# Retiming of the per-couple transpose, split and spread schedule in the step plan

A Trainium2 kernel in raw Bass, reviewed for correctness before it was run.

## The reference

~~~python
import numpy as np
import jax
import jax.numpy as jnp
def _softmax(x, axis=-1):
    return jax.nn.softmax(x, axis=axis)
def _gelu(x):
    return jax.nn.gelu(x, approximate=True)
def _silu(x):
    return jax.nn.silu(x)
def _sigmoid(x):
    return jax.nn.sigmoid(x)
def _layernorm(x, axis=-1, eps=1e-05):
    m = jnp.mean(x, axis=axis, keepdims=True)
    v = jnp.var(x, axis=axis, keepdims=True)
    return (x - m) / jnp.sqrt(v + eps)
def _scatter_add(tgt, idx, src, axis=0):
    return tgt.at[idx].add(src)
def _segment_sum(src, seg, n):
    return jax.ops.segment_sum(src, seg, n)
kernel_name = 'mk_dlrm_tower_d1_rec_r8_eac613'
def setup_inputs(seed: int=0):
    np.random.seed(seed)
    _w = jnp.asarray
    def _rec_inputs():
        import jax
        import jax.numpy as jnp
        _tk = jax.random.key(seed)
        dense_ctx = jax.random.normal(jax.random.fold_in(_tk, 190), (512, 16), jnp.float32)
        ids = jnp.stack([jax.random.randint(jax.random.fold_in(_tk, 200 + f), (512,), 0, v, jnp.int32) for f, v in enumerate([1000, 1000, 1000, 1250, 12500, 1000, 1250, 125000, 12500, 1250, 1250, 1250, 1250, 12500, 1000, 125000, 125000, 1250, 1000, 1250, 12500, 12500, 12500, 1250, 1250, 1000, 12500, 1250, 1250, 1000, 1250, 1250])], axis=1)
        tbl_0 = 0.05 * jax.random.normal(jax.random.fold_in(_tk, 500 + 0), (1000, 64), jnp.float32)
        tbl_1 = 0.05 * jax.random.normal(jax.random.fold_in(_tk, 500 + 1), (1000, 64), jnp.float32)
        tbl_2 = 0.05 * jax.random.normal(jax.random.fold_in(_tk, 500 + 2), (1000, 64), jnp.float32)
        tbl_3 = 0.05 * jax.random.normal(jax.random.fold_in(_tk, 500 + 3), (1250, 64), jnp.float32)
        tbl_4 = 0.05 * jax.random.normal(jax.random.fold_in(_tk, 500 + 4), (12500, 64), jnp.float32)
        tbl_5 = 0.05 * jax.random.normal(jax.random.fold_in(_tk, 500 + 5), (1000, 64), jnp.float32)
        tbl_6 = 0.05 * jax.random.normal(jax.random.fold_in(_tk, 500 + 6), (1250, 64), jnp.float32)
        tbl_7 = 0.05 * jax.random.normal(jax.random.fold_in(_tk, 500 + 7), (125000, 64), jnp.float32)
        tbl_8 = 0.05 * jax.random.normal(jax.random.fold_in(_tk, 500 + 8), (12500, 64), jnp.float32)
        tbl_9 = 0.05 * jax.random.normal(jax.random.fold_in(_tk, 500 + 9), (1250, 64), jnp.float32)
        tbl_10 = 0.05 * jax.random.normal(jax.random.fold_in(_tk, 500 + 10), (1250, 64), jnp.float32)
        tbl_11 = 0.05 * jax.random.normal(jax.random.fold_in(_tk, 500 + 11), (1250, 64), jnp.float32)
        tbl_12 = 0.05 * jax.random.normal(jax.random.fold_in(_tk, 500 + 12), (1250, 64), jnp.float32)
        tbl_13 = 0.05 * jax.random.normal(jax.random.fold_in(_tk, 500 + 13), (12500, 64), jnp.float32)
        tbl_14 = 0.05 * jax.random.normal(jax.random.fold_in(_tk, 500 + 14), (1000, 64), jnp.float32)
        tbl_15 = 0.05 * jax.random.normal(jax.random.fold_in(_tk, 500 + 15), (125000, 64), jnp.float32)
        tbl_16 = 0.05 * jax.random.normal(jax.random.fold_in(_tk, 500 + 16), (125000, 64), jnp.float32)
        tbl_17 = 0.05 * jax.random.normal(jax.random.fold_in(_tk, 500 + 17), (1250, 64), jnp.float32)
        tbl_18 = 0.05 * jax.random.normal(jax.random.fold_in(_tk, 500 + 18), (1000, 64), jnp.float32)
        tbl_19 = 0.05 * jax.random.normal(jax.random.fold_in(_tk, 500 + 19), (1250, 64), jnp.float32)
        tbl_20 = 0.05 * jax.random.normal(jax.random.fold_in(_tk, 500 + 20), (12500, 64), jnp.float32)
        tbl_21 = 0.05 * jax.random.normal(jax.random.fold_in(_tk, 500 + 21), (12500, 64), jnp.float32)
        tbl_22 = 0.05 * jax.random.normal(jax.random.fold_in(_tk, 500 + 22), (12500, 64), jnp.float32)
        tbl_23 = 0.05 * jax.random.normal(jax.random.fold_in(_tk, 500 + 23), (1250, 64), jnp.float32)
        tbl_24 = 0.05 * jax.random.normal(jax.random.fold_in(_tk, 500 + 24), (1250, 64), jnp.float32)
        tbl_25 = 0.05 * jax.random.normal(jax.random.fold_in(_tk, 500 + 25), (1000, 64), jnp.float32)
        tbl_26 = 0.05 * jax.random.normal(jax.random.fold_in(_tk, 500 + 26), (12500, 64), jnp.float32)
        tbl_27 = 0.05 * jax.random.normal(jax.random.fold_in(_tk, 500 + 27), (1250, 64), jnp.float32)
        tbl_28 = 0.05 * jax.random.normal(jax.random.fold_in(_tk, 500 + 28), (1250, 64), jnp.float32)
        tbl_29 = 0.05 * jax.random.normal(jax.random.fold_in(_tk, 500 + 29), (1000, 64), jnp.float32)
        tbl_30 = 0.05 * jax.random.normal(jax.random.fold_in(_tk, 500 + 30), (1250, 64), jnp.float32)
        tbl_31 = 0.05 * jax.random.normal(jax.random.fold_in(_tk, 500 + 31), (1250, 64), jnp.float32)
        _rk = jax.random.fold_in(_tk, 7)
        W_top1 = 0.0606339 * jax.random.normal(jax.random.fold_in(_tk, 801), (272, 512), jnp.float32)
        W_top2 = 0.0441942 * jax.random.normal(jax.random.fold_in(_tk, 802), (512, 256), jnp.float32)
        W_top3 = 0.0625 * jax.random.normal(jax.random.fold_in(_tk, 803), (256, 1), jnp.float32)
        b_top1 = jnp.zeros((512,), jnp.float32)
        b_top2 = jnp.zeros((256,), jnp.float32)
        return (dense_ctx, ids, tbl_0, tbl_1, tbl_2, tbl_3, tbl_4, tbl_5, tbl_6, tbl_7, tbl_8, tbl_9, tbl_10, tbl_11, tbl_12, tbl_13, tbl_14, tbl_15, tbl_16, tbl_17, tbl_18, tbl_19, tbl_20, tbl_21, tbl_22, tbl_23, tbl_24, tbl_25, tbl_26, tbl_27, tbl_28, tbl_29, tbl_30, tbl_31, W_top1, b_top1, W_top2, b_top2, W_top3)
    dense_ctx, ids, tbl_0, tbl_1, tbl_2, tbl_3, tbl_4, tbl_5, tbl_6, tbl_7, tbl_8, tbl_9, tbl_10, tbl_11, tbl_12, tbl_13, tbl_14, tbl_15, tbl_16, tbl_17, tbl_18, tbl_19, tbl_20, tbl_21, tbl_22, tbl_23, tbl_24, tbl_25, tbl_26, tbl_27, tbl_28, tbl_29, tbl_30, tbl_31, W_top1, b_top1, W_top2, b_top2, W_top3 = _rec_inputs()
    def _L0_rec_setup():
        import jax, jax.numpy as jnp
        import numpy as np
        EMB_DIM = 64
        NUM_FIELDS = 32
        NUM_PAIRS = NUM_FIELDS * (NUM_FIELDS - 1) // 2
        D1 = 256
        BATCH = 256
        key = jax.random.key(seed)
        k1, k2, k3 = jax.random.split(key, 3)
        feat_emb = jax.random.normal(k1, (BATCH, NUM_FIELDS, EMB_DIM), dtype=jnp.float32)
        lim_k = float(np.sqrt(6.0 / (EMB_DIM + EMB_DIM)))
        kernel = jax.random.uniform(k2, (EMB_DIM, NUM_PAIRS, EMB_DIM), minval=-lim_k, maxval=lim_k, dtype=jnp.float32)
        lim_w = float(np.sqrt(6.0 / (NUM_PAIRS + D1)))
        W = jax.random.uniform(k3, (D1, NUM_PAIRS), minval=-lim_w, maxval=lim_w, dtype=jnp.float32)
        b = jnp.zeros((D1,), dtype=jnp.float32)
        return {'feat_emb': feat_emb, 'kernel': kernel, 'W': W, 'b': b}
    _L0_rec_all = _L0_rec_setup()
    _L0_rec_in = {k: v for k, v in _L0_rec_all.items() if k in ('kernel', 'W', 'b')}
    del _L0_rec_all
    return {'dense_ctx': dense_ctx, 'ids': ids, 'tbl_0': tbl_0, 'tbl_1': tbl_1, 'tbl_2': tbl_2, 'tbl_3': tbl_3, 'tbl_4': tbl_4, 'tbl_5': tbl_5, 'tbl_6': tbl_6, 'tbl_7': tbl_7, 'tbl_8': tbl_8, 'tbl_9': tbl_9, 'tbl_10': tbl_10, 'tbl_11': tbl_11, 'tbl_12': tbl_12, 'tbl_13': tbl_13, 'tbl_14': tbl_14, 'tbl_15': tbl_15, 'tbl_16': tbl_16, 'tbl_17': tbl_17, 'tbl_18': tbl_18, 'tbl_19': tbl_19, 'tbl_20': tbl_20, 'tbl_21': tbl_21, 'tbl_22': tbl_22, 'tbl_23': tbl_23, 'tbl_24': tbl_24, 'tbl_25': tbl_25, 'tbl_26': tbl_26, 'tbl_27': tbl_27, 'tbl_28': tbl_28, 'tbl_29': tbl_29, 'tbl_30': tbl_30, 'tbl_31': tbl_31, 'W_top1': W_top1, 'b_top1': b_top1, 'W_top2': W_top2, 'b_top2': b_top2, 'W_top3': W_top3, 'L0_rec_kernel': _L0_rec_in['kernel'], 'L0_rec_W': _L0_rec_in['W'], 'L0_rec_b': _L0_rec_in['b']}
def reference(dense_ctx, ids, tbl_0, tbl_1, tbl_2, tbl_3, tbl_4, tbl_5, tbl_6, tbl_7, tbl_8, tbl_9, tbl_10, tbl_11, tbl_12, tbl_13, tbl_14, tbl_15, tbl_16, tbl_17, tbl_18, tbl_19, tbl_20, tbl_21, tbl_22, tbl_23, tbl_24, tbl_25, tbl_26, tbl_27, tbl_28, tbl_29, tbl_30, tbl_31, W_top1, b_top1, W_top2, b_top2, W_top3, L0_rec_kernel, L0_rec_W, L0_rec_b):
    import jax
    import jax.numpy as jnp
    def _L0_rec_ref(feat_emb, kernel, W, b):
        import jax, jax.numpy as jnp
        import numpy as np
        EMB_DIM = 64
        NUM_FIELDS = 32
        NUM_PAIRS = NUM_FIELDS * (NUM_FIELDS - 1) // 2
        D1 = 256
        BATCH = 256
        num_fields = feat_emb.shape[1]
        rows, cols = np.triu_indices(num_fields, k=1)
        p = feat_emb[:, rows, :]
        q = feat_emb[:, cols, :]
        pij = jnp.einsum('bpe,dpe,bpd->bp', p, kernel, q)
        return pij @ W.T + b
    e = jnp.stack([tbl_0[ids[:, 0]], tbl_1[ids[:, 1]], tbl_2[ids[:, 2]], tbl_3[ids[:, 3]], tbl_4[ids[:, 4]], tbl_5[ids[:, 5]], tbl_6[ids[:, 6]], tbl_7[ids[:, 7]], tbl_8[ids[:, 8]], tbl_9[ids[:, 9]], tbl_10[ids[:, 10]], tbl_11[ids[:, 11]], tbl_12[ids[:, 12]], tbl_13[ids[:, 13]], tbl_14[ids[:, 14]], tbl_15[ids[:, 15]], tbl_16[ids[:, 16]], tbl_17[ids[:, 17]], tbl_18[ids[:, 18]], tbl_19[ids[:, 19]], tbl_20[ids[:, 20]], tbl_21[ids[:, 21]], tbl_22[ids[:, 22]], tbl_23[ids[:, 23]], tbl_24[ids[:, 24]], tbl_25[ids[:, 25]], tbl_26[ids[:, 26]], tbl_27[ids[:, 27]], tbl_28[ids[:, 28]], tbl_29[ids[:, 29]], tbl_30[ids[:, 30]], tbl_31[ids[:, 31]]], axis=1)
    z = _L0_rec_ref(e, L0_rec_kernel, L0_rec_W, L0_rec_b)
    z = z.reshape(z.shape[0], -1)
    h = jnp.concatenate([z, dense_ctx], axis=1)
    h = jnp.maximum(h @ W_top1 + b_top1, 0.0)
    h = jnp.maximum(h @ W_top2 + b_top2, 0.0)
    y = h @ W_top3
    return y
_drawn_inputs = setup_inputs
def setup_inputs(seed=0):
    import zlib
    import numpy as np
    out = dict(_drawn_inputs(seed))
    spreads = {'b_top1': (0.0, 0.1), 'b_top2': (0.0, 0.1), 'L0_rec_b': (0.0, 0.1)}
    factors = {'tbl_0': 3.37,
     'tbl_1': 3.376,
     'tbl_2': 3.261,
     'tbl_3': 3.295,
     'tbl_4': 3.389,
     'tbl_5': 3.449,
     'tbl_6': 3.074,
     'tbl_7': 3.337,
     'tbl_8': 3.372,
     'tbl_9': 3.153,
     'tbl_10': 3.337,
     'tbl_11': 3.409,
     'tbl_12': 3.138,
     'tbl_13': 3.322,
     'tbl_14': 3.433,
     'tbl_15': 3.421,
     'tbl_16': 3.602,
     'tbl_17': 3.23,
     'tbl_18': 3.199,
     'tbl_19': 2.995,
     'tbl_20': 3.051,
     'tbl_21': 3.463,
     'tbl_22': 3.704,
     'tbl_23': 2.921,
     'tbl_24': 3.386,
     'tbl_25': 3.027,
     'tbl_26': 3.465,
     'tbl_27': 3.439,
     'tbl_28': 3.572,
     'tbl_29': 3.501,
     'tbl_30': 3.194,
     'tbl_31': 3.471}
    for name, (base, spread) in spreads.items():
        noise = np.random.default_rng([zlib.crc32(name.encode()), seed]).standard_normal(out[name].shape)
        drawn = base * np.exp(spread * noise) if base else spread * noise
        out[name] = jnp.asarray(drawn.astype(out[name].dtype))
    for name, factor in factors.items():
        out[name] = (out[name] * factor).astype(out[name].dtype)
    return out
~~~

## The kernel before

This version passed the check below.

~~~python
from contextlib import ExitStack
import numpy as np
import concourse.bass as bass
from concourse import mybir
F32 = mybir.dt.float32
F32R = mybir.dt.float32r
I32 = mybir.dt.int32
U32 = mybir.dt.uint32
ALU = mybir.AluOpType
ACT = mybir.ActivationFunctionType
P = 128
BATCH = 512
BT = BATCH // P
FIELDS = 32
D = 64
COUPLES = FIELDS // 2
PAIRS = FIELDS * (FIELDS - 1) // 2
D1 = 256
DENSE = 16
H1 = 512
H2 = 256
GROUPS = COUPLES * (COUPLES - 1) // 2
GROUP_COLS = 4 * D
CHUNK_GROUPS = 8
CHUNK_COLS = CHUNK_GROUPS * GROUP_COLS
HALF_COLS = CHUNK_COLS // 2
GROUP_CHUNKS = GROUPS // CHUNK_GROUPS
DIAG = GROUP_CHUNKS
T_SLOTS = 3
PROD_SLOTS = 4
Q_SLOTS = 3
S_SLOTS = 2
R_SLOTS = 3
RAW_SLOTS = 3
HI_SLOTS = 2
STRIP = 32
FILL_TILES = 64
FILLS = 4
def make_plan():
    steps, first = [], {}
    for n in range(COUPLES):
        first[n] = len(steps)
        steps += [("group", m, n) for m in range(n)]
        if n % 2:
            steps.append(("diag", n - 1, n))
    group_step = [k for k, s in enumerate(steps) if s[0] == "group"]
    last_use = {}
    for k, (kind, m, n) in enumerate(steps):
        last_use[n] = k
        if kind == "diag":
            last_use[m] = k
    couples_at = {k: [] for k in range(len(steps))}
    late_couples_at = {k: [] for k in range(len(steps))}
    for n in range(COUPLES):
        at = first[n] if n < 7 else first[n] - 4 if n < 9 else first[n - 1] + 1
        couples_at[at].append(n)
        late_couples_at[at + (1 if at < first[n] else 0)].append(n)
    order = [0, DIAG] + list(range(1, GROUP_CHUNKS))
    chunks_at = {k: [] for k in range(len(steps))}
    for c in order:
        at = 0 if c == DIAG or c < R_SLOTS else group_step[c * CHUNK_GROUPS] - 14
        chunks_at[at].append(c)
    return steps, group_step, last_use, couples_at, late_couples_at, chunks_at, order
STEPS, GROUP_STEP, LAST_USE, COUPLES_AT, LATE_COUPLES_AT, CHUNKS_AT, CHUNK_ORDER = make_plan()
N_STEPS = len(STEPS)
BATCHES = N_STEPS // 2
FILL_BATCHES = FILL_TILES // 4
LAG = 3
def pair_index(i, j):
    return i * FIELDS - i * (i + 1) // 2 + j - i - 1
def chunk_pairs():
    return [pair_index(2 * m + half, 2 * n + jj)
            for kind, m, n in STEPS if kind == "group" for jj in range(2) for half in range(2)]
def diag_pairs():
    return [pair_index(2 * m, 2 * m + 1) for m in range(COUPLES)]
def slot_pairs():
    rows = [PAIRS] * (FILLS * P)
    for k, (kind, m, n) in enumerate(STEPS):
        for jj in range(2):
            tile = 2 * k + jj
            row = tile // FILL_TILES * P + STRIP * (tile % 4) + 2 * (tile % FILL_TILES // 4)
            if kind == "group":
                rows[row] = pair_index(2 * m, 2 * n + jj)
                rows[row + 1] = pair_index(2 * m + 1, 2 * n + jj)
            else:
                c = (m, n)[jj]
                rows[row] = pair_index(2 * c, 2 * c + 1)
    return rows
def build(nc, ids, tables, k_chunks, w_slots, b_pair, w1, b1, w2, b2, w3, dense_t, out):
    with ExitStack() as ctx:
        def sb(name, shape, dt=F32):
            return ctx.enter_context(nc.sbuf_tensor(name, shape, dt))
        def sem(name):
            return ctx.enter_context(nc.semaphore(name))
        ids_sb = sb("ids_sb", [P, FIELDS, BT], I32)
        emb = sb("emb", [P, BT, FIELDS * D])
        et = sb("et", [P, COUPLES, BATCH])
        split = sb("split", [P, S_SLOTS, 2, BATCH], F32R)
        q = sb("q", [P, Q_SLOTS, 2, 2, BATCH], F32R)
        raw = sb("raw", [P, RAW_SLOTS, HALF_COLS])
        khi = sb("khi", [P, HI_SLOTS, HALF_COLS], F32R)
        r = sb("r", [P, R_SLOTS, CHUNK_COLS], F32R)
        rdiag = sb("rdiag", [P, CHUNK_COLS], F32R)
        prod = sb("prod", [P, PROD_SLOTS, 2, BATCH])
        pij = sb("pij", [P, FILLS, BATCH])
        ident = sb("ident", [P, P])
        sel = sb("sel", [P, 2 * STRIP - 2])
        w_sb = sb("w_sb", [P, 2, FILLS * P])
        bp_sb = sb("bp_sb", [P, 2])
        w1_sb = sb("w1_sb", [P, 2, H1])
        w1d_sb = sb("w1d_sb", [DENSE, H1])
        b1_sb = sb("b1_sb", [P, H1 // P])
        w2_sb = sb("w2_sb", [P, H1 // P, H2])
        b2_sb = sb("b2_sb", [P, H2 // P])
        w3_sb = sb("w3_sb", [P, H2 // P])
        dense_sb = sb("dense_sb", [DENSE, BATCH])
        wc = sb("wc", [P, FILLS, H1])
        bc = sb("bc", [P, H1 // P])
        y_sb = sb("y_sb", [1, BATCH])
        h1 = emb[:, 0, :].rearrange("p (m b) -> p m b", b=BATCH)
        h2 = emb[:, 1, 0:2 * BATCH].rearrange("p (m b) -> p m b", b=BATCH)
        ps = ctx.enter_context(nc.psum_tensor("ps", [P, 8, BATCH], F32))
        def t_tile(k):
            s = k % T_SLOTS
            return ps[:, 2 * s:2 * s + 2, :]
        ACC, TP = 6, 7
        H1_BANK = (4, 5, 0, 1)
        H2_BANK = (2, 3)
        ids_loaded = sem("ids_loaded")
        weights_loaded = sem("weights_loaded")
        mlp_loaded = sem("mlp_loaded")
        gathered = [sem(f"gathered{m}") for m in range(COUPLES)]
        raw_loaded = [sem(f"raw_loaded{s}") for s in range(RAW_SLOTS)]
        r_spread = [sem(f"r_spread{s}") for s in range(R_SLOTS)]
        diag_spread = sem("diag_spread")
        q_spread = [sem(f"q_spread{s}") for s in range(Q_SLOTS)]
        consts_zeroed = sem("consts_zeroed")
        ident_ready = sem("ident_ready")
        sel_ready = sem("sel_ready")
        wc_summed = sem("wc_summed")
        wc_ready = sem("wc_ready")
        bc_summed = sem("bc_summed")
        bc_ready = sem("bc_ready")
        transposed = sem("transposed")
        et_ready = sem("et_ready")
        q_hi_ready = sem("q_hi_ready")
        q_lo_ready = sem("q_lo_ready")
        k_hi_ready = sem("k_hi_ready")
        k_lo_ready = sem("k_lo_ready")
        t_ready = sem("t_ready")
        prod_ready = sem("prod_ready")
        pairs_summed = sem("pairs_summed")
        pij_ready = sem("pij_ready")
        h1_summed = sem("h1_summed")
        h1_ready = [sem(f"h1_ready{m}") for m in range(H1 // P)]
        h2_summed = sem("h2_summed")
        h2_ready = [sem(f"h2_ready{m}") for m in range(H2 // P)]
        y_summed = sem("y_summed")
        y_ready = sem("y_ready")
        stored = sem("stored")
        place = {c: s for s, c in enumerate(CHUNK_ORDER)}
        def wait_chunk_spread(eng, c):
            if c == DIAG:
                eng.wait_ge(diag_spread, 64)
            else:
                eng.wait_ge(r_spread[c % R_SLOTS], 64 * (c // R_SLOTS + 1))
        def wait_q_spread(eng, n):
            eng.wait_ge(q_spread[n % Q_SLOTS], 64 * (n // Q_SLOTS + 1))
        block = ctx.enter_context(nc.Block())
        @block.sync
        def _(sp):
            def load_chunk(s):
                if s >= RAW_SLOTS:
                    wait_chunk_spread(sp, CHUNK_ORDER[s - RAW_SLOTS])
                sp.dma_start(raw[:, s % RAW_SLOTS, :], k_chunks[CHUNK_ORDER[s]]).then_inc(
                    raw_loaded[s % RAW_SLOTS], 16)
            def spread_chunk(c):
                s = place[c]
                sp.wait_ge(k_lo_ready, s + 1)
                if c != DIAG and c >= R_SLOTS:
                    sp.wait_ge(t_ready, GROUP_STEP[(c - R_SLOTS + 1) * CHUNK_GROUPS - 1] + 1)
                dst = rdiag[:, :] if c == DIAG else r[:, c % R_SLOTS, :]
                done = diag_spread if c == DIAG else r_spread[c % R_SLOTS]
                for row, src in ((0, khi[:, s % HI_SLOTS, :].bitcast(F32)), (D, raw[:, s % RAW_SLOTS, :])):
                    for half in range(2):
                        sp.dma_start(dst[row:row + D, half * HALF_COLS:(half + 1) * HALF_COLS].bitcast(F32),
                                     src[half * D:(half + 1) * D, :]).then_inc(done, 16)
            sp.dma_start(ids_sb[:, :, :], ids).then_inc(ids_loaded, 16)
            for s in range(2):
                load_chunk(s)
            sp.dma_start(w_sb[:, :, :], w_slots).then_inc(weights_loaded, 16)
            sp.dma_start(w1_sb[:, :, :], w1[0:D1, :].rearrange("(o p) m -> p o m", p=P)).then_inc(weights_loaded, 16)
            sp.dma_start(bp_sb[:, :], b_pair).then_inc(weights_loaded, 16)
            sp.dma_start(b1_sb[:, :], b1).then_inc(weights_loaded, 16)
            load_chunk(2)
            sp.dma_start(w1d_sb[:, :], w1[D1:D1 + DENSE, :]).then_inc(mlp_loaded, 16)
            sp.dma_start(dense_sb[:, :], dense_t).then_inc(mlp_loaded, 16)
            sp.dma_start(w2_sb[:, :, :], w2.rearrange("(k p) m -> p k m", p=P)).then_inc(mlp_loaded, 16)
            sp.dma_start(b2_sb[:, :], b2).then_inc(mlp_loaded, 16)
            sp.dma_start(w3_sb[:, :], w3).then_inc(mlp_loaded, 16)
            for k in range(N_STEPS):
                for c in CHUNKS_AT[k]:
                    spread_chunk(c)
                    s = place[c] - 1 + RAW_SLOTS
                    if RAW_SLOTS <= s < len(CHUNK_ORDER):
                        load_chunk(s)
            sp.wait_ge(y_ready, 1)
            sp.dma_start(out.rearrange("b o -> o b"), y_sb[:, :]).then_inc(stored, 16)
            sp.wait_ge(stored, 16)
        @block.gpsimd
        def _(pool):
            nc.gpsimd.memset(ident[:, :], 0.0).then_inc(consts_zeroed, 1)
            pool.wait_ge(consts_zeroed, 1)
            nc.gpsimd.affine_select(out=ident[:, :], in_=ident[:, :], compare_op=ALU.not_equal, fill=1.0,
                                    base=0, pattern=[[-1, P]], channel_multiplier=1).then_inc(ident_ready, 1)
            pool.wait_ge(ids_loaded, 16)
            for f in range(FIELDS):
                for bt in range(BT):
                    pool.indirect_dma_start(
                        emb[:, bt, f * D:(f + 1) * D], None, tables[f],
                        bass.IndirectOffsetOnAxis(ids_sb[:, f, bt:bt + 1].bitcast(U32), 0),
                    ).then_inc(gathered[f // 2], 16)
        @block.scalar
        def _(act):
            def chunk_hi(c):
                s = place[c]
                act.wait_ge(raw_loaded[s % RAW_SLOTS], 16 * (s // RAW_SLOTS + 1))
                if s >= HI_SLOTS:
                    wait_chunk_spread(act, CHUNK_ORDER[s - HI_SLOTS])
                nc.scalar.activation(khi[:, s % HI_SLOTS, :], raw[:, s % RAW_SLOTS, :],
                                     ACT.Copy).then_inc(k_hi_ready, 1)
            def couple_hi(n):
                act.wait_ge(transposed, n + 1)
                nc.scalar.activation(et[:, n, :], ps[:, TP, :], ACT.Copy).then_inc(et_ready, 1)
                if n >= S_SLOTS:
                    wait_q_spread(act, n - S_SLOTS)
                nc.scalar.activation(split[:, n % S_SLOTS, 0, :], ps[:, TP, :], ACT.Copy).then_inc(q_hi_ready, 1)
            def spread_couple(n):
                act.wait_ge(q_lo_ready, n + 1)
                if n >= Q_SLOTS:
                    act.wait_ge(t_ready, LAST_USE[n - Q_SLOTS] + 1)
                for field in range(2):
                    for half in range(2):
                        act.dma_start(
                            q[half * D:(half + 1) * D, n % Q_SLOTS, field, :, :].bitcast(F32),
                            split[field * D:(field + 1) * D, n % S_SLOTS, :, :].bitcast(F32),
                        ).then_inc(q_spread[n % Q_SLOTS], 16)
            def take_pairs(f):
                act.wait_ge(pairs_summed, FILL_BATCHES * (f + 1))
                nc.scalar.activation(pij[:, f, :], ps[:, ACC, :], ACT.Copy).then_inc(pij_ready, 1)
            for k in range(N_STEPS):
                for c in CHUNKS_AT[k]:
                    chunk_hi(c)
                for n in COUPLES_AT[k]:
                    couple_hi(n)
                    if n < FILLS:
                        act.wait_ge(wc_summed, n + 1)
                        nc.scalar.activation(wc[:, n, :], ps[:, TP, :], ACT.Copy).then_inc(wc_ready, 1)
                for n in LATE_COUPLES_AT[k]:
                    spread_couple(n)
                b = (k - LAG) // 2
                if k % 2 and k > LAG and (b + 1) % FILL_BATCHES == 0:
                    take_pairs(b // FILL_BATCHES)
            take_pairs(FILLS - 1)
            act.wait_ge(bc_ready, 1)
            for m in range(0, H1 // P, 2):
                act.wait_ge(h1_summed, m + 1)
                nc.scalar.activation(h1[:, m, :], ps[:, H1_BANK[m], :], ACT.Relu,
                                     bias=bc[:, m:m + 1]).then_inc(h1_ready[m], 1)
            act.wait_ge(mlp_loaded, 80)
            act.wait_ge(h2_summed, 1)
            nc.scalar.activation(h2[:, 0, :], ps[:, H2_BANK[0], :], ACT.Relu,
                                 bias=b2_sb[:, 0:1]).then_inc(h2_ready[0], 1)
            act.wait_ge(y_summed, 1)
            nc.scalar.activation(y_sb[:, :], ps[0:1, TP, :], ACT.Copy).then_inc(y_ready, 1)
        @block.vector
        def _(dve):
            def chunk_lo(c):
                s = place[c]
                dve.wait_ge(k_hi_ready, s + 1)
                nc.vector.tensor_tensor(raw[:, s % RAW_SLOTS, :], raw[:, s % RAW_SLOTS, :],
                                        khi[:, s % HI_SLOTS, :].bitcast(F32),
                                        ALU.subtract).then_inc(k_lo_ready, 1)
            def couple_lo(n):
                dve.wait_ge(q_hi_ready, n + 1)
                nc.vector.tensor_tensor(split[:, n % S_SLOTS, 1, :], et[:, n, :],
                                        split[:, n % S_SLOTS, 0, :].bitcast(F32),
                                        ALU.subtract).then_inc(q_lo_ready, 1)
            def multiply(k):
                kind, m, n = STEPS[k]
                dve.wait_ge(t_ready, k + 1)
                if k >= PROD_SLOTS:
                    dve.wait_ge(pairs_summed, (k - PROD_SLOTS) // 2 + 1)
                p_i = et[:, m, :].unsqueeze(1).broadcast_to([P, 2, BATCH]) if kind == "group" else et[:, m:n + 1, :]
                nc.vector.tensor_tensor(prod[:, k % PROD_SLOTS, :, :], t_tile(k), p_i,
                                        ALU.mult).then_inc(prod_ready, 1)
            nc.vector.memset(sel[:, :], 0.0).then_inc(sel_ready, 1)
            dve.wait_ge(sel_ready, 1)
            nc.vector.memset(sel[0:D, STRIP - 2:STRIP - 1], 1.0).then_inc(sel_ready, 1)
            nc.vector.memset(sel[D:P, STRIP - 1:STRIP], 1.0).then_inc(sel_ready, 1)
            dve.wait_ge(bc_summed, 1)
            dve.wait_ge(weights_loaded, 64)
            nc.vector.tensor_tensor(bc[:, :], ps[:, 4, 0:H1 // P], b1_sb[:, :], ALU.add).then_inc(bc_ready, 1)
            for k in range(N_STEPS):
                for c in CHUNKS_AT[k]:
                    chunk_lo(c)
                for n in LATE_COUPLES_AT[k]:
                    couple_lo(n)
                multiply(k)
            for m in range(1, H1 // P, 2):
                dve.wait_ge(h1_summed, m + 1)
                dve.wait_ge(bc_ready, 1)
                nc.vector.tensor_scalar(h1[:, m, :], ps[:, H1_BANK[m], :], bc[:, m:m + 1], 0.0,
                                        ALU.add, ALU.max).then_inc(h1_ready[m], 1)
            dve.wait_ge(mlp_loaded, 80)
            dve.wait_ge(h2_summed, 2)
            nc.vector.tensor_scalar(h2[:, 1, :], ps[:, H2_BANK[1], :], b2_sb[:, 1:2], 0.0,
                                    ALU.add, ALU.max).then_inc(h2_ready[1], 1)
        @block.tensor
        def _(pe):
            def transpose_couple(n):
                pe.wait_ge(gathered[n], 16 * 2 * BT)
                if n >= 1:
                    pe.wait_ge(q_hi_ready, n)
                    pe.wait_ge(wc_ready, min(n, FILLS))
                for bt in range(BT):
                    last = nc.tensor.transpose(ps[:, TP, bt * P:(bt + 1) * P],
                                               emb[:, bt, 2 * n * D:2 * (n + 1) * D], ident[:, :])
                last.then_inc(transposed, 1)
            def contract(k):
                kind, m, n = STEPS[k]
                if kind == "group":
                    g = GROUP_STEP.index(k)
                    c = g // CHUNK_GROUPS
                    at = g % CHUNK_GROUPS * GROUP_COLS
                    weights = [r[:, c % R_SLOTS, at + jj * P:at + (jj + 1) * P] for jj in range(2)]
                    right = [q[:, n % Q_SLOTS, jj] for jj in range(2)]
                else:
                    c = DIAG
                    weights = [rdiag[:, x * P:(x + 1) * P] for x in (m, n)]
                    right = [q[:, x % Q_SLOTS, 1] for x in (m, n)]
                    wait_q_spread(pe, m)
                wait_chunk_spread(pe, c)
                wait_q_spread(pe, n)
                if k >= T_SLOTS:
                    pe.wait_ge(prod_ready, k - T_SLOTS + 1)
                for jj in range(2):
                    for part in range(2):
                        last = nc.tensor.matmul(t_tile(k)[:, jj, :], weights[jj], right[jj][:, part, :],
                                                start=(part == 0), stop=(part == 1))
                last.then_inc(t_ready, 1)
            def sum_pairs(b):
                pe.wait_ge(prod_ready, 2 * b + 2)
                at = b % FILL_BATCHES
                if b >= FILL_BATCHES and at == 0:
                    pe.wait_ge(pij_ready, b // FILL_BATCHES)
                for x in range(4):
                    k = 2 * b + x // 2
                    last = nc.tensor.matmul(ps[STRIP * x:STRIP * (x + 1), ACC, :],
                                            sel[:, STRIP - 2 - 2 * at:2 * STRIP - 2 - 2 * at],
                                            prod[:, k % PROD_SLOTS, x % 2, :],
                                            start=(at == 0), stop=(at == FILL_BATCHES - 1))
                last.then_inc(pairs_summed, 1)
            def fold_weights(f):
                pe.wait_ge(weights_loaded, 64)
                pe.wait_ge(q_hi_ready, f + 1)
                for o in range(2):
                    last = nc.tensor.matmul(ps[:, TP, :], w_sb[:, o, f * P:(f + 1) * P], w1_sb[:, o, :],
                                            start=(o == 0), stop=(o == 1))
                last.then_inc(wc_summed, 1)
            pe.wait_ge(weights_loaded, 64)
            for m in range(H1 // P):
                for o in range(2):
                    last = nc.tensor.matmul(ps[:, 4, m:m + 1], w1_sb[:, o, m * P:(m + 1) * P], bp_sb[:, o:o + 1],
                                            start=(o == 0), stop=(o == 1))
            last.then_inc(bc_summed, 1)
            pe.wait_ge(ident_ready, 1)
            pe.wait_ge(sel_ready, 3)
            for k in range(N_STEPS):
                for n in COUPLES_AT[k]:
                    transpose_couple(n)
                    if n < FILLS:
                        fold_weights(n)
                if k == 2:
                    pe.wait_ge(bc_ready, 1)
                contract(k)
                if k % 2 and k >= LAG:
                    sum_pairs((k - LAG) // 2)
            def h1_early(m):
                nc.tensor.matmul(ps[:, H1_BANK[m], :], w1d_sb[:, m * P:(m + 1) * P], dense_sb[:, :],
                                 start=True, stop=False)
                for f in range(FILLS - 1):
                    nc.tensor.matmul(ps[:, H1_BANK[m], :], wc[:, f, m * P:(m + 1) * P], pij[:, f, :],
                                     start=False, stop=False)
            pe.wait_ge(mlp_loaded, 80)
            pe.wait_ge(pij_ready, FILLS - 1)
            pe.wait_ge(prod_ready, N_STEPS - 2)
            for m in (0, 1):
                h1_early(m)
            sum_pairs(BATCHES - 1)
            for m in (2, 3):
                h1_early(m)
            pe.wait_ge(pij_ready, FILLS)
            for m in range(H1 // P):
                nc.tensor.matmul(ps[:, H1_BANK[m], :], wc[:, FILLS - 1, m * P:(m + 1) * P], pij[:, FILLS - 1, :],
                                 start=False, stop=True).then_inc(h1_summed, 1)
            for kk in range(H1 // P):
                pe.wait_ge(h1_ready[kk], 1)
                for m in range(H2 // P):
                    mm = nc.tensor.matmul(ps[:, H2_BANK[m], :], w2_sb[:, kk, m * P:(m + 1) * P], h1[:, kk, :],
                                          start=(kk == 0), stop=(kk == H1 // P - 1))
                    if kk == H1 // P - 1:
                        mm.then_inc(h2_summed, 1)
            for kk in range(H2 // P):
                pe.wait_ge(h2_ready[kk], 1)
                mm = nc.tensor.matmul(ps[0:1, TP, :], w3_sb[:, kk:kk + 1], h2[:, kk, :],
                                      start=(kk == 0), stop=(kk == H2 // P - 1))
            mm.then_inc(y_summed, 1)
def kernel(**inputs):
    import numpy as _np
    import concourse.bacc as _bacc
    from concourse import mybir as _mybir
    from concourse.bass_utils import run_bass_kernel_spmd as _run
    a = {name: _np.asarray(x) for name, x in inputs.items()}
    k = a["L0_rec_kernel"]
    group_part = k[:, _np.array(chunk_pairs()), :].reshape(D, GROUP_CHUNKS, 2, HALF_COLS)
    diag_part = _np.concatenate([k[:, _np.array(diag_pairs()), :], _np.zeros((D, COUPLES, D), k.dtype)], axis=2)
    k_chunks = _np.concatenate([group_part, diag_part.reshape(D, 1, 2, HALF_COLS)], axis=1)
    k_chunks = k_chunks.transpose(1, 2, 0, 3).reshape(GROUP_CHUNKS + 1, P, HALF_COLS)
    w = _np.concatenate([a["L0_rec_W"], _np.zeros((D1, 1), k.dtype)], axis=1)[:, _np.array(slot_pairs())]
    arrays = {
        "ids": a["ids"].reshape(BT, P, FIELDS).transpose(1, 2, 0),
        "k_chunks": k_chunks,
        "w_slots": w.reshape(2, P, FILLS * P).transpose(1, 0, 2),
        "b_pair": a["L0_rec_b"].reshape(2, P).T,
        "w1": a["W_top1"],
        "b1": a["b_top1"].reshape(H1 // P, P).T,
        "w2": a["W_top2"],
        "b2": a["b_top2"].reshape(H2 // P, P).T,
        "w3": a["W_top3"].reshape(H2 // P, P).T,
        "dense_t": a["dense_ctx"].T,
    }
    for f in range(FIELDS):
        arrays[f"tbl_{f}"] = a[f"tbl_{f}"]
    arrays = {f"in_{name}": _np.ascontiguousarray(x) for name, x in arrays.items()}
    nc = _bacc.Bacc("TRN2", target_bir_lowering=False, num_devices=1)
    dram = {name[3:]: nc.dram_tensor(name, x.shape, _mybir.dt.from_np(x.dtype), kind="ExternalInput").ap()
            for name, x in arrays.items()}
    out = nc.dram_tensor("out_0", (BATCH, 1), _mybir.dt.float32, kind="ExternalOutput").ap()
    tables = [dram.pop(f"tbl_{f}") for f in range(FIELDS)]
    build(nc, tables=tables, out=out, **dram)
    result = _run(nc, [arrays], core_ids=[0])
    return result.results[0]["out_0"]
~~~

## The change

The plan decides at which step each couple of fields is transposed, split into high and low parts, and spread into its `q` slot. The change replaces a three-case rule with a uniform one: a couple is prepared when the previous couple's steps begin, and from couple 5 on its low part and spread follow one step later. This should give the spread DMAs a full couple's worth of contractions to hide behind and keep TensorE from waiting on `q_spread`.

~~~diff
--- before.py
+++ after.py
@@ -51,11 +51,11 @@
             last_use[m] = k
     couples_at = {k: [] for k in range(len(steps))}
     late_couples_at = {k: [] for k in range(len(steps))}
     for n in range(COUPLES):
-        at = first[n] if n < 7 else first[n] - 4 if n < 9 else first[n - 1] + 1
+        at = first[max(n - 1, 0)]
         couples_at[at].append(n)
-        late_couples_at[at + (1 if at < first[n] else 0)].append(n)
+        late_couples_at[at + (1 if n > 4 else 0)].append(n)
     order = [0, DIAG] + list(range(1, GROUP_CHUNKS))
     chunks_at = {k: [] for k in range(len(steps))}
     for c in order:
         at = 0 if c == DIAG or c < R_SLOTS else group_step[c * CHUNK_GROUPS] - 14
~~~

## The check

The check is the build for the chip, then a run in the instruction-level simulator with its race detector on. The run must end, and the outputs must be finite and agree with the reference within bounds. The ways it can end:

A. it passes
B. a data race: two accesses to the same memory (SBUF, PSUM or DRAM) that nothing orders, a PSUM bank conflict among them
C. a semaphore race: a wait that different increments can meet, or an increment or clear that is not ordered with a wait and can change what the wait sees
D. deadlock or hang: instructions wait on each other for ever, whether the build finds the cycle, the simulator stops, or the run times out
E. NaN or inf turns up in an output or on the way
F. wrong values: finite, but they differ from the reference by more than the check allows
G. a read of memory that was never written or still holds another tile's data, or an access out of bounds
H. the build refuses the kernel: no space, an operand or instruction that the hardware rules do not allow, or a check of the builder such as low-precision accumulation
I. the chip stops the program with an error

## The review, before the run

Only `make_plan` changes, so buffers, shapes, matmuls and wait formulas are as before. What moves is the program order of ScalarE, VectorE and TensorE relative to their own waits.

**The plan in numbers.** Couple 0 adds no steps, so `first[0] = first[1] = 0`. Then `first` is 2, 4, 8, 12, 18, 24, 32, … for n = 2, 3, 4, 5, 6, 7, 8, …, and `N_STEPS` stays 128.
- Old rule: `COUPLES_AT[0] = [0, 1]`, with couple 2 at step 2.
- New rule, `at = first[max(n - 1, 0)]`: couples 0, 1 and 2 all get step 0. Couple 3 gets step 2, couple 4 step 4, couple 5 step 8.
- `LATE_COUPLES_AT[0]` is also `[0, 1, 2]`, because the delay applies only for `n > 4`.

**`split` slots on ScalarE (least trusted place).** `S_SLOTS = 2`, and `couple_hi(n)` holds `if n >= S_SLOTS: wait_q_spread(act, n - S_SLOTS)`. For n = 2 this waits for `q_spread[0] >= 64`. The only increments of `q_spread` are the four DMAs in `spread_couple`, which ScalarE itself issues through `act.dma_start`.

In the step loop, `for n in COUPLES_AT[k]: couple_hi(n)` finishes before `for n in LATE_COUPLES_AT[k]: spread_couple(n)` starts. At k = 0 the ScalarE stream is therefore `couple_hi(0)`, `couple_hi(1)`, `couple_hi(2)`, then `spread_couple(0)`. The wait in `couple_hi(2)` sits ahead of the only instructions that can satisfy it.

The other engines at that point:
- TensorE: `transpose_couple(2)` needs `q_hi_ready >= 2` and `wc_ready >= 2`, both met, so `transposed` reaches 3. `fold_weights(2)` then waits for `q_hi_ready >= 3` and stops.
- ScalarE: it copies `et[:, 2, :]`, then waits on `q_spread[0]`, which stays at 0. `q_hi_ready` stays at 2.
- VectorE: `couple_lo(0)` and `couple_lo(1)` run, and `couple_lo(2)` waits for `q_hi_ready >= 3`. It never reaches `multiply(0)`.
- SP: it spreads chunks 0, DIAG, 1 and 2, then stops at the first `t_ready` wait, because `contract(0)` is never issued.
- GpSimd finishes its gathers, but nothing there increments `q_spread`.

No engine can release ScalarE. Under the old plan couple 2 came at step 2, after `spread_couple(0)` at step 0, so the wait could be met.

**Other couples under the new plan.**
- `couple_hi(3)` at step 2 needs spread 1 and `couple_hi(4)` at step 4 needs spread 2, both issued at step 0. `couple_hi(5)` at step 8 needs spread 3, issued at step 2. Later ones have more room.
- `q` reuse: spread 3 at step 2 needs `t_ready >= 2`; spread 5 at step 9 needs 8; spread 7 at step 19 needs 18; spread 9 at step 33 needs 32; spread 15 at step 99 needs 98. Each count is reached by contractions of earlier steps.
- Step 0 is the only step that receives more couples than there are `split` slots.

**Checked and safe.**
- Bank `TP`: transposes wait on `q_hi_ready` and `wc_ready`, and folds wait on `q_hi_ready >= f + 1`. No access is unordered before the stall.
- Kernel chunks: `CHUNKS_AT`, `raw`, `khi` and `r` are untouched. The four step-0 chunks depend only on SP, ScalarE, VectorE and TensorE work placed ahead of the couples.
- `q_spread` waits are in multiples of 64, and four DMAs give 64.
- Plan keys: every `at` and `at + 1` lies below 128, so there is no `KeyError`.
- SBUF, PSUM, dtypes and numerics are unchanged from a version that passed.

A: 2%. B: 1%. C: 1%. D: 94%. E: 0.3%. F: 0.5%. G: 0.5%. H: 0.5%. I: 0.2%.

Forecast: D

## The result

The version deadlocked.

~~~text
DeadlockException: Deadlock detected!
simulate(): machine quiescent with 22 timeline(s) still parked — deadlock:
  core 0 I-1311: parked on DeviceAcquire { device: Engine { engine: PE, component: WAIT_STAGE }, role: OTHER, parts: DeviceParts { mask: 65535, mode: 0 } }
  core 0 I-1311: parked on SemWait { wait: SyncWait { sync_type: semaphore, id: 138, ant_name: Some("q_hi_ready"), wait_mode: sem_ge_imm, wait_value: Some(3), wait_reg: None }, receive_overhead_ns: 29 }
  core 0 I-1312: parked on DeviceAcquire { device: Engine { engine: PE, component: WAIT_STAGE }, role: OTHER, parts: DeviceParts { mask: 65535, mode: 0 } }
  core 0 I-1314: parked on DeviceAcquire { device: Engine { engine: PE, component: WAIT_STAGE }, role: OTHER, parts: DeviceParts { mask: 65535, mode: 0 } }
  core 0 I-2687: parked on SemWait { wait: SyncWait { sync_type: semaphore, id: 96, ant_name: Some("barrier_Pool_Activation_PE_DVE_SP_gather"), wait_mode: sem_ge_imm, wait_value: Some(4), wait_reg: None }, receive_overhead_ns: 8 }
  core 0 I-603: parked on SemWait { wait: SyncWait { sync_type: semaphore, id: 126, ant_name: Some("q_spread0"), wait_mode: sem_ge_imm, wait_value: Some(64), wait_reg: None }, receive_overhead_ns: 8 }
  core 0 I-605: parked on DeviceAcquire { device: Engine { engine: Activation, component: WAIT_STAGE }, role: OTHER, parts: DeviceParts { mask: 65535, mode: 0 } }
  core 0 I-607: parked on DeviceAcquire { device: Engine { engine: Activation, component: WAIT_STAGE }, role: OTHER, parts: DeviceParts { mask: 65535, mode: 0 } }
  core 0 I-829: parked on SemWait { wait: SyncWait { sync_type: semaphore, id: 138, ant_name: Some("q_hi_ready"), wait_mode: sem_ge_imm, wait_value: Some(3), wait_reg: None }, receive_overhead_ns: 7 }
  core 0 I-831: parked on DeviceAcquire { device: Engine { engine: DVE, component: WAIT_STAGE }, role: OTHER, parts: DeviceParts { mask: 65535, mode: 0 } }
  core 0 I-833: parked on DeviceAcquire { device: Engine { engine: DVE, component: WAIT_STAGE }, role: OTHER, parts: DeviceParts { mask: 65535, mode: 0 } }
  core 0 I-835: parked on DeviceAcquire { device: Engine { engine: DVE, component: WAIT_STAGE }, role: OTHER, parts: DeviceParts { mask: 65535, mode: 0 } }
  core 0 I-837: parked on DeviceAcquire { device: Engine { engine: DVE, component: WAIT_STAGE }, role: OTHER, parts: DeviceParts { mask: 65535, mode: 0 } }
  core 0 I-839: parked on DeviceAcquire { device: Engine { engine: DVE, component: WAIT_STAGE }, role: OTHER, parts: DeviceParts { mask: 65535, mode: 0 } }
[cut]
~~~

## The repair

A later version passed the same check. Against the failing version:

~~~diff
--- before.py
+++ after.py
@@ -256,8 +256,11 @@
                     if n < FILLS:
                         act.wait_ge(wc_summed, n + 1)
                         nc.scalar.activation(wc[:, n, :], ps[:, TP, :], ACT.Copy).then_inc(wc_ready, 1)
+                    if n in LATE_COUPLES_AT[k]:
+                        spread_couple(n)
                 for n in LATE_COUPLES_AT[k]:
-                    spread_couple(n)
+                    if n not in COUPLES_AT[k]:
+                        spread_couple(n)
                 b = (k - LAG) // 2
                 if k % 2 and k > LAG and (b + 1) % FILL_BATCHES == 0:
                     take_pairs(b // FILL_BATCHES)
~~~

## Why

**The fault.** The new plan line `at = first[max(n - 1, 0)]` uses `first[0] = first[1] = 0`. Couples 0, 1 and 2 therefore all land at step 0. Because `late_couples_at[at + (1 if n > 4 else 0)]` adds nothing for them, all three are also spread at step 0. The old rule put couple 2 at `first[2] = 2`, so step 0 held only two couples.

`S_SLOTS` is 2, so couple 2 reuses the `split` slot of couple 0. `couple_hi(n)` guards this with `wait_q_spread(act, n - S_SLOTS)`, which for n = 2 is `q_spread[0] >= 64`.

**Order on ScalarE at step 0.**
1. `for n in COUPLES_AT[k]` runs `couple_hi(0)`, `couple_hi(1)`, then `couple_hi(2)` with that wait.
2. `for n in LATE_COUPLES_AT[k]` runs `spread_couple(0)`, whose four `act.dma_start` calls are the first to increment `q_spread[0]`.

The waiter comes earlier in the stream than the only instructions that can release it, so ScalarE waits on itself for ever.

**The other engines follow.** `couple_hi(2)` has not written the high part, so `q_hi_ready` stays at 2.
- TensorE passes `transpose_couple(2)` and stops in `fold_weights(2)` at `pe.wait_ge(q_hi_ready, f + 1)`, which is 3.
- VectorE stops in `couple_lo(2)` at `dve.wait_ge(q_hi_ready, n + 1)`, also 3, before `multiply(0)`.

**The message.** The tool shows one wait on `q_spread0` for 64 and two on `q_hi_ready` for 3. One of those two, I-1311, also has a line that names PE. The other stands just before entries parked on the DVE `WAIT_STAGE`. The `q_spread0` wait stands just before entries parked on the Activation `WAIT_STAGE`. The `WAIT_STAGE` entries of other instructions read as work queued behind these waits. The barrier wait for 4 fits an engine that had finished its own part, as GpSimd could.

**The repair.** The plan stays as changed. Inside the first loop, `if n in LATE_COUPLES_AT[k]: spread_couple(n)` issues a couple's spread after its own `couple_hi` and, for n < `FILLS`, its `wc` copy. Leaving out the `wc` copies, step 0 becomes hi 0, spread 0, hi 1, spread 1, hi 2, spread 2. The wait of `couple_hi(2)` now follows the DMAs that satisfy it. `spread_couple(0)` itself waits for `q_lo_ready >= 1`, which VectorE's `couple_lo(0)` gives once the step-0 chunks are done and `q_hi_ready` is 1, so this wait adds no cycle.

The guard `if n not in COUPLES_AT[k]` in the second loop does not break the deadlock. It keeps couples 0 to 4 from being spread twice, which would upset the multiples of 64 counted on `q_spread`. Couples from 5 on, spread one step later, still go through the second loop.

This is a cure: no wait was removed or lowered, and slot reuse keeps its protection. The repaired version passed the same check.

**Not settled.** The list is cut after 14 of the 22 timelines, so SP's place is not shown. By the code, its next unmet wait is `sp.wait_ge(k_lo_ready, s + 1)` for chunk 3 at step 13, since VectorE never reaches that chunk. Keeping couple 2 out of step 0 in the plan should also avoid the cycle (not run).

## On a chip

It would hang on a chip too: the Trainium skill (Trainium Architecture — The Big Picture) gives each engine its own instruction stream, synchronised only by semaphores, and by the code ScalarE waits for an increment from DMAs that stand later in its own stream. The skill's hang page (Debugging Trainium Hangs) lists unsatisfiable semaphore waits as a cause of hangs, which end in an execution timeout. This version was not run on a chip.

## The review in hindsight

The review was right on letter and cause. The deciding step was working out that couples 0, 1 and 2 all get step 0, setting that against `S_SLOTS = 2`, and then listing the ScalarE stream of step 0 in order: "The wait in `couple_hi(2)` sits ahead of the only instructions that can satisfy it." Its predicted stops, `q_spread[0]` at 64 on ScalarE and `q_hi_ready` at 3 on TensorE and VectorE, are the values the tool printed.

One side detail is wrong. It says SP "stops at the first `t_ready` wait". In `spread_chunk` the line `sp.wait_ge(k_lo_ready, s + 1)` comes before the `t_ready` wait. For chunk 3 it needs 5, while VectorE has made only 4 before `couple_lo(2)`. SP therefore stops there first. This does not touch the cycle or the forecast.

## What to carry to other kernels

When a schedule table moves work to earlier steps, expand the first few entries and compare the number of items per step with the slot count of every ring those items pass through. If one engine both waits for a slot and later issues the DMA that frees it, a step with more items than slots deadlocks whenever all the waits are emitted before all the frees. Interleaving each item's fill and release, as the passing version does for couples spread in their own step, puts the wait behind the DMAs that increment it without weakening the guard. The release's own waits then come earlier in the stream too, and have to be checked in the same way.
